# A change to a kernel

A Trainium2 kernel in Tile for eight cores. Each change is traced through the code before it is run; then its result is given, and at the end why.

## The kernel

This version passes the check below.

~~~python
from concourse import mybir
import concourse.bass as bass
AF = mybir.ActivationFunctionType
ALU = mybir.AluOpType
BF = mybir.dt.bfloat16
F32 = mybir.dt.float32
U32 = mybir.dt.uint32
RANKS = ("core_a", "core_b", "hbm")
NEG = -1.0e30
EPS = 1e-5
def input_shard_spec():
    return {"x": (RANKS, None, None), "ctx_1024": (RANKS, None, None)}
def kernel(tc, ins, outs):
    nc = tc.nc
    PE, ACT, DVE, POOL = nc.tensor, nc.scalar, nc.vector, nc.gpsimd
    PSUM = bass.MemoryType.PSUM
    out = outs[0]
    G = 2
    NB = 4
    xin = ins["x"][:, :, :].rearrange("b s d -> (b s) d")
    cin = ins["ctx_1024"][:, :, :].rearrange("b s d -> (b s) d")
    cst = tc.tile_pool(name="cst", bufs=1)
    wk = tc.tile_pool(name="wk", bufs=1)
    pacc = tc.tile_pool(name="pacc", bufs=1, space=PSUM)
    pS = tc.tile_pool(name="pS", bufs=4, space=PSUM)
    pW = tc.tile_pool(name="pW", bufs=1, space=PSUM)
    pM = tc.tile_pool(name="pM", bufs=2, space=PSUM)
    with cst as cst, wk as wk, pacc as pacc, pS as pS, pM as pM, pW as pW:
        ACT.preload_act_table_set("natural_log_exp_and_others")
        def W(name, shape=(128, 128)):
            return cst.tile(list(shape), BF, name=name)
        BQ, BK, BV, BO, BQ2, BK2, BV2, BO2, BG = range(9)
        brow = W("brow", (128, 9 * 128))
        x_sb = [W(f"x{g}", (128, 2, 128)) for g in range(G)]
        c_sb = W("c", (128, G, 2, 128))
        xr = W("xr", (128, G, 2, 128))
        def ldw(eng, name, key):
            t = W(name)
            eng.dma_start(out=t[:], in_=ins[key][:, :])
            return t
        def ldb(eng, k, key, n=128):
            eng.dma_start(out=brow[0:1, k * 128:k * 128 + n], in_=ins[key][0:n].unsqueeze(0))
        def nosync(inst, prev, why):
            tc.add_manual_dep(inst.ins, prev.ins.name, mybir.DependencyInfo(
                mybir.DependencyClass.NoSync, mybir.DependencyReason.DATA), reason=why)
        bc = W("bc", (128, 6))
        bcf = cst.tile([128, 6], F32, name="bcf")
        def ldc(eng, k, key):
            eng.dma_start(out=bc[:, k:k + 1], in_=ins[key][:].unsqueeze(1))
        sp = nc.sync
        sp.dma_start(out=x_sb[0][:], in_=xin[0:256, :].rearrange("(q p) d -> p q d", q=2))
        wq = ldw(sp, "wq", "L0_attn_Wq")
        wkk = ldw(sp, "wkk", "L0_attn_Wk")
        sp.dma_start(out=x_sb[1][:], in_=xin[256:512, :].rearrange("(q p) d -> p q d", q=2))
        wv = ldw(sp, "wv", "L0_attn_Wv")
        sp.dma_start(out=c_sb[:].rearrange("p g q d -> p (g q) d"), in_=cin.rearrange("(k p) d -> p k d", p=128))
        wk2 = ldw(sp, "wk2", "L0_xattn_Wk")
        wv2 = ldw(sp, "wv2", "L0_xattn_Wv")
        wq2 = ldw(sp, "wq2", "L0_xattn_Wq")
        wo2 = ldw(sp, "wo2", "L0_xattn_Wo")
        sp.dma_start(out=xr[:].rearrange("p g q d -> p g (q d)"), in_=xin.rearrange("(g p q) d -> p g (q d)", g=G, q=2))
        wo = ldw(sp, "wo", "L0_attn_Wo")
        ldb(sp, BO, "L0_attn_bo")
        sw = POOL
        ident = W("ident")
        DVE.memset(ident[:], 1.0)
        POOL.affine_select(out=ident[:], in_=ident[:], compare_op=ALU.is_equal, fill=0.0, base=0,
                           pattern=[[-1, 128]], channel_multiplier=1)
        m16 = cst.tile([128, 16], F32, name="m16")
        DVE.memset(m16[:], 1.0)
        POOL.affine_select(out=m16[:], in_=m16[:], compare_op=ALU.is_ge, fill=0.0, base=0,
                           pattern=[[-8, 16]], channel_multiplier=1)
        POOL.affine_select(out=m16[:], in_=m16[:], compare_op=ALU.is_ge, fill=0.0, base=7,
                           pattern=[[8, 16]], channel_multiplier=-1)
        cm = W("cm", (128, 2, 64))
        DVE.memset(cm[:], 0.0)
        pl_last = POOL.affine_select(out=cm[0:64], in_=cm[0:64], compare_op=ALU.is_ge, fill=NEG, base=0,
                                     pattern=[[0, 2], [-1, 64]], channel_multiplier=1)
        with tc.issue_after(pl_last.ins):
            ldc(sw, 0, "L0_attn_bq")
            ldc(sw, 1, "L0_attn_bk")
            rel = W("rel", (64, 8))
            sw.dma_start(out=rel[:], in_=ins["L0_attn_rel_key"][192:256, :])
            ldc(sw, 2, "L0_attn_bv")
            ldc(sw, 3, "L0_xattn_bk")
            ldc(sw, 4, "L0_xattn_bq")
            ldc(sw, 5, "L0_xattn_bv")
            ldb(sw, BO2, "L0_xattn_bo")
            w1 = W("w1", (128, 4, 128))
            sw.dma_start(out=w1[:], in_=ins["L0_ffn_W1"][:, :, :].rearrange("e r d -> (e r) d").rearrange("(c p) d -> p c d", p=128))
            wg = W("wg", (8, 128))
            sw.dma_start(out=wg[:], in_=ins["L0_ffn_Wg"][:, :])
            ldb(sw, BG, "L0_ffn_bg", 8)
            w2 = W("w2", (128, 8, 64))
            sw.dma_start(out=w2[:], in_=ins["L0_ffn_W2"][:, :, :].rearrange("e d r -> d e r"))
            iota8 = cst.tile([128, 8], F32, name="iota8")
            pl_last = POOL.iota(iota8[:], pattern=[[1, 8]], base=0, channel_multiplier=0, allow_small_or_imprecise_dtypes=True)
        e0 = W("e0", (128, 256))
        DVE.memset(e0[:], 0.0)
        DVE.memset(e0[0:1, :], 1.0)
        ones = W("ones", (128, 256))
        DVE.memset(ones[:], 1.0)
        mhalf = cst.tile([128, 2], F32, name="mhalf")
        DVE.memset(mhalf[:], -0.5)
        epsb = cst.tile([128, 1], F32, name="epsb")
        DVE.memset(epsb[:], EPS)
        m4 = cst.tile([128, 4], F32, name="m4")
        DVE.tensor_reduce(m4[:], m16[:].rearrange("p (t h) -> p h t", t=4), mybir.AxisListType.X, ALU.add)
        mask4 = W("mask4", (128, 4, 256))
        for h in range(4):
            DVE.tensor_scalar(mask4[:, h, :], ones[:], m4[:, h:h + 1], None, ALU.mult)
        vb = [[W(f"vb{a}{g}", (128, NB, 2, 4, 9)) for g in range(G)] for a in range(2)]
        for a in range(2):
            for g in range(G):
                DVE.memset(vb[a][g][:, :, :, :, 8:9], 1.0)
        rr = W("rr", (128, 192))
        DVE.memset(rr[:, 128:192], 0.0)
        relr = W("relr", (64, 2, 2, 2, 4, 8))
        DVE.memset(relr[:], 0.0)
        wps = pW.tile([128, 512], F32, name="wps")
        def warm(n, after=None, cols=128):
            for _ in range(n):
                i = PE.matmul(wps[:, 0:cols], e0[:, 0:128], ones[:, 0:cols], start=True, stop=True, skip_group_check=True)
                if after is not None:
                    nosync(i, after, "fills an idle gap")
        def build_rr(prev):
            for u in range(2):
                nosync(DVE.tensor_copy(relr[:, u, :, u, :, :], rel[:].unsqueeze(1).unsqueeze(1).broadcast_to([64, 2, 4, 8])),
                       prev, "rel lands later")
            nosync(DVE.tensor_copy(bcf[:, 0:2], bc[:, 0:2]), prev, "lands later")
            t = pM.tile([128, 512], F32, name="m")
            for u in range(2):
                PE.matmul(t[:, u * 64:(u + 1) * 64], relr[:, u].rearrange("p w u h d -> p (w u h d)"), ident[0:64, 0:64],
                          start=True, stop=True, skip_group_check=True)
            DVE.tensor_copy(rr[:, 0:128], t[:, 0:128])
        def tpose(dst, srcs, eng, view=None, add=None):
            n = len(srcs)
            w = srcs[0].shape[0]
            ps = pM.tile([128, 1024], BF, name="m")
            for k, s in enumerate(srcs):
                PE.transpose(ps[:, k * w:(k + 1) * w], s, ident[0:w, 0:w])
            src = ps[:, 0:n * w]
            if view is not None:
                src = view(src)
            if add is not None:
                DVE.tensor_scalar(dst, src, add, None, ALU.add)
            elif eng is ACT:
                ACT.copy(dst, src)
            else:
                DVE.tensor_copy(dst, src)
        def bias_lhs(k):
            return brow[0:1, k * 128:(k + 1) * 128]
        acc_t = pacc.tile([128, G, 2, 128], F32, name="acc")
        acc = [acc_t[:, g] for g in range(G)]
        def ln(src, g, tag):
            st = wk.tile([128, 2, 6], F32, name=f"st{tag}{g}")
            mv = wk.tile([128, 2, 2], F32, name=f"mv{tag}{g}")
            rs = wk.tile([128, 2], F32, name=f"rs{tag}{g}")
            xn = wk.tile([128, 2, 128], BF, name=f"xn{tag}{g}")
            for q in range(2):
                DVE.bn_stats(st[:, q, :], src[:, q, :])
            for q in range(2):
                DVE.bn_aggr(mv[:, q, :], st[:, q, :])
            if tag == "c":
                POOL.tensor_scalar(rs[:], mv[:, :, 1], EPS, None, ALU.add)
                POOL.tensor_tensor(rs[:], rs[:], mhalf[:], ALU.pow)
            else:
                ACT.activation(rs[:], mv[:, :, 1], AF.Ln, bias=epsb[:, 0:1])
                ACT.activation(rs[:], rs[:], AF.Exp, scale=-0.5)
            for q in range(2):
                LASTX[0] = DVE.tensor_scalar(xn[:, q, :], src[:, q, :], mv[:, q, 0:1], rs[:, q:q + 1], ALU.subtract, ALU.mult)
            return xn
        LASTX = [None]
        def tp_x(xn, g, tag):
            xt = wk.tile([128, 256], BF, name=f"xt{tag}{g}")
            tpose(xt[:], [xn[:, 0, :], xn[:, 1, :]], DVE)
            return xt[:]
        def k_proj(a, g, lhsT, srcT, bk):
            ps = pM.tile([128, 512], F32, name="m")
            PE.matmul(ps[:, 0:256], lhsT, srcT, start=True, stop=True)
            kt = wk.tile([128, NB, 64], BF, name=f"kt{a}{g}")
            ACT.activation(kt[:].rearrange("p b j -> p (b j)"), ps[:, 0:256], AF.Identity, bias=bcf[:, bk:bk + 1])
            return kt
        def v_proj(a, g, wmat, srcT):
            ps = pM.tile([128, 512], F32, name="m")
            for b in range(NB):
                for u in range(2):
                    PE.matmul(ps[u * 64:(u + 1) * 64, b * 64:(b + 1) * 64], srcT[:, b * 64:(b + 1) * 64],
                              wmat.rearrange("k (w u n) -> k w u n", w=2, u=2)[:, :, u, :], start=True,
                              stop=True, tile_position=(0, u * 64), skip_group_check=True)
            ACT.copy(vb[a][g][:, :, :, :, 0:8], ps[:, 0:256].rearrange("p (b w h d) -> p b w h d", b=NB, w=2, d=8))
        def q_proj(a, g, lhsT, srcT, bq):
            ps = pM.tile([128, 512], F32, name="m")
            PE.matmul(ps[:, 0:256], lhsT, srcT, start=True, stop=True)
            qs = wk.tile([128, 256], BF, name=f"qs{a}{g}")
            DVE.tensor_scalar(qs[:], ps[:, 0:256], bcf[:, bq:bq + 1], None, ALU.add)
            qm = wk.tile([128, 4, 256], BF, name=f"qm{a}{g}")
            DVE.tensor_tensor(qm[:], qs[:].unsqueeze(1).broadcast_to([128, 4, 256]), mask4[:], ALU.mult)
            return qm
        def new_pt(a, g):
            return wk.tile([128, 2, 4, NB, 64], BF, name=f"pt{a}{g}")
        def s2_mask(ih):
            ss = []
            for w in range(2):
                s = pS.tile([128, 4, NB, 32], F32, name="s")
                ss.append(s)
                PE.matmul(s[:].rearrange("p h b i -> p (h b) i"), cm[:].rearrange("p u j -> p (u j)"),
                          ident[:, ih * 32:(ih + 1) * 32].unsqueeze(1).broadcast_to([128, 16, 32]), start=True, stop=False, skip_group_check=True)
            return ss
        def s2_qk(ss, ih, qm, kt):
            for b in range(NB):
                c0 = b * 64 + ih * 32
                for w in range(2):
                    for u in range(2):
                        r0 = (w * 2 + u) * 32
                        PE.matmul(ss[w][u * 64:(u + 1) * 64, :, b, :], kt[r0:r0 + 32, b, :], qm[r0:r0 + 32, :, c0:c0 + 32],
                                  start=False, stop=False, tile_position=(r0, u * 64), skip_group_check=True)
        def s2_bias(ss, ih, qm, pt):
            for ii in range(32):
                i = ih * 32 + ii
                for w in range(2):
                    PE.matmul(ss[w][:, :, :, ii], rr[w * 64:(w + 1) * 64, 63 - i:191 - i],
                              qm[w * 64:(w + 1) * 64].rearrange("p h (b i) -> p h b i", b=NB)[:, :, :, i],
                              start=False, stop=(ii == 31), tile_position=(w * 64, 0), skip_group_check=True)
            for w in range(2):
                ACT.activation(pt[:, w, :, :, ih * 32:(ih + 1) * 32], ss[w][:], AF.Exp, scale=8 ** -0.5)
        def s5(bp, qm, kt, pt):
            qv = qm[:].rearrange("p h (q b i) -> p h b q i", q=2, b=NB)
            ss = [pS.tile([128, 4, 2, 64], F32, name="s") for w in range(2)]
            for x in range(2):
                for w in range(2):
                    for u in range(2):
                        r0 = (w * 2 + u) * 32
                        PE.matmul(ss[w][u * 64:(u + 1) * 64, :, x, :], kt[r0:r0 + 32, bp * 2 + x, :], qv[r0:r0 + 32, :, bp * 2 + x],
                                  start=True, stop=True, tile_position=(r0, u * 64), skip_group_check=True)
            for w in range(2):
                LAST[0] = ACT.activation(pt[:, w, :, bp * 2:bp * 2 + 2, :], ss[w][:], AF.Exp)
        LAST = [None]
        def av(a, g, pt):
            o = [pS.tile([128, 512], F32, name="s") for u in range(2)]
            for w in range(2):
                for b in range(NB):
                    for h in range(4):
                        for u in range(2):
                            bp, xx = b // 2, b % 2
                            c0 = ((bp * 2 + w) * 4 + h) * 9
                            PE.matmul(o[u][xx * 64:(xx + 1) * 64, c0:c0 + 9],
                                      pt[u * 64:(u + 1) * 64, w, h, b, :], vb[a][g][u * 64:(u + 1) * 64, b, w, h, :],
                                      start=True, stop=True, tile_position=(u * 64, xx * 64), skip_group_check=True)
            rz = wk.tile([128, 2, 4, 4], F32, name=f"rz{a}{g}")
            on = wk.tile([128, 4, 2, 4, 8], BF, name=f"on{a}{g}")
            for u in range(2):
                ov = o[u][:, 0:144].rearrange("p (k h n) -> p k h n", n=9, h=4)
                DVE.reciprocal(rz[:, u], ov[:, :, :, 8])
                DVE.tensor_tensor(on[:, :, u], ov[:, :, :, 0:8], rz[:, u].unsqueeze(3).broadcast_to([128, 4, 4, 8]), ALU.mult)
            return on
        def tp_o(a, g, on):
            ot = wk.tile([128, 256], BF, name=f"ot{a}{g}")
            ov2 = on[:].rearrange("p (bp w) u h d -> p bp (w u h d)", bp=2)
            bv = bcf[:, 2 + 3 * a:3 + 3 * a]
            if a == 0:
                tpose(ot[:], [ov2[:, 0, :], ov2[:, 1, :]], DVE, add=bv)
                return ot[:].rearrange("d (p q) -> d q p", q=2)
            tpose(ot[:].rearrange("d (q b i) -> d b q i", q=2, b=NB), [ov2[:, 0, :], ov2[:, 1, :]], DVE,
                  view=lambda s: s.rearrange("d (b q i) -> d b q i", q=2, b=NB), add=bv)
            return ot[:].rearrange("d (q p) -> d q p", q=2)
        def w_o(g, lhs, wo_):
            for q in range(2):
                PE.matmul(acc[g][:, q, :], lhs[:, q, :], wo_, start=False, stop=True, skip_group_check=True)
        def init_acc():
            PE.matmul(acc_t[:].rearrange("p g q d -> p (g q d)"), ident[:], xr[:].rearrange("p g q d -> p (g q d)"), start=True, stop=False, skip_group_check=True)
            PE.matmul(acc_t[:].rearrange("p g q d -> p (g q) d"), e0[0:1, 0:128], bias_lhs(BO).unsqueeze(1).broadcast_to([1, 4, 128]), start=False, stop=True, skip_group_check=True)
        def bias_o2(g):
            PE.matmul(acc[g], e0[0:1, 0:128], bias_lhs(BO2).unsqueeze(1).broadcast_to([1, 2, 128]), start=False, stop=True, skip_group_check=True)
        def tp_c(g):
            ct = wk.tile([128, 256], BF, name=f"ct{g}")
            tpose(ct[:], [c_sb[:, g, 0, :], c_sb[:, g, 1, :]], DVE)
            return ct[:]
        def late(inst):
            tc.add_manual_dep(inst.ins, LAST[0].ins.name, mybir.DependencyInfo(
                mybir.DependencyClass.NoSync, mybir.DependencyReason.DATA), reason="one table switch")
        def logits(g, xt):
            lg = pM.tile([128, 512], F32, name="m")
            for q in range(2):
                PE.matmul(lg[:, q * 8:q * 8 + 8], xt[:, q * 128:(q + 1) * 128], wgt[:], start=True, stop=False, skip_group_check=True)
                PE.matmul(lg[:, q * 8:q * 8 + 8], e0[0:1, 0:128], brow[0:1, BG * 128:BG * 128 + 8], start=False, stop=True, skip_group_check=True)
            ls = wk.tile([128, 2, 8], F32, name=f"ls{g}")
            DVE.tensor_copy(ls[:].rearrange("p q e -> p (q e)"), lg[:, 0:16])
            m8 = wk.tile([128, 2, 8], F32, name=f"m8{g}")
            ix = wk.tile([128, 2, 8], U32, name=f"ix{g}")
            for q in range(2):
                DVE.max(m8[:, q, :], ls[:, q, :])
            for q in range(2):
                DVE.max_index(ix[:, q, :], m8[:, q, :], ls[:, q, :])
            df = wk.tile([128, 2], F32, name=f"df{g}")
            DVE.tensor_tensor(df[:], m8[:, :, 0], m8[:, :, 1], ALU.subtract)
            th = wk.tile([128, 2], F32, name=f"th{g}")
            late(ACT.activation(th[:], df[:], AF.Tanh, scale=0.5))
            ixf = wk.tile([128, 2, 2], F32, name=f"ixf{g}")
            DVE.tensor_copy(ixf[:], ix[:, :, 0:2])
            eq = wk.tile([128, 4, 8], F32, name=f"eq{g}")
            DVE.tensor_tensor(eq[:], iota8[:].unsqueeze(1).broadcast_to([128, 4, 8]),
                              ixf[:].rearrange("p q k -> p (q k)").unsqueeze(2).broadcast_to([128, 4, 8]), ALU.is_equal)
            gw = wk.tile([128, 2, 2], F32, name=f"gw{g}")
            DVE.tensor_scalar(gw[:, :, 0], th[:], 1.0, None, ALU.add)
            DVE.tensor_scalar(gw[:, :, 1], th[:], -1.0, 1.0, ALU.mult, ALU.add)
            DVE.tensor_tensor(eq[:], eq[:], gw[:].rearrange("p q k -> p (q k)").unsqueeze(2).broadcast_to([128, 4, 8]), ALU.mult)
            gt = wk.tile([128, 2, 8], BF, name=f"gt{g}")
            eqv = eq[:].rearrange("p (q k) e -> p q k e", q=2)
            DVE.tensor_tensor(gt[:], eqv[:, :, 0, :], eqv[:, :, 1, :], ALU.add)
            return gt
        def hidden(g, xt):
            hs = wk.tile([128, 4, 256], BF, name=f"hs{g}")
            for ch in range(2):
                h = pS.tile([128, 512], F32, name="s")
                for k in range(2):
                    PE.matmul(h[:, k * 256:(k + 1) * 256], w1t[:, ch * 2 + k, :], xt[:], start=True, stop=True, skip_group_check=True)
                late(ACT.activation(hs[:, ch * 2:ch * 2 + 2, :].rearrange("p c t -> p (c t)"), h[:], AF.Gelu))
            return hs
        def gated(g, hs, gt):
            hg = wk.tile([128, 4, 256], BF, name=f"hg{g}")
            for ch in range(2):
                gp = pS.tile([128, 512], F32, name="s")
                for k in range(2):
                    for q in range(2):
                        c0 = k * 256 + q * 128
                        e = (ch * 2 + k) * 2
                        for z in range(2):
                            PE.matmul(gp[z * 64:(z + 1) * 64, c0:c0 + 128], gt[:, q, e + z:e + z + 1].broadcast_to([128, 64]), ident[:],
                                      start=True, stop=True, tile_position=(0, z * 64), skip_group_check=True)
                DVE.tensor_tensor(hg[:, ch * 2:ch * 2 + 2, :].rearrange("p c t -> p (c t)"),
                                  hs[:, ch * 2:ch * 2 + 2, :].rearrange("p c t -> p (c t)"), gp[:], ALU.mult)
            return hg
        def w_2(g, hg, c):
            for q in range(2):
                PE.matmul(acc[g][:, q, :], hg[:, c, q * 128:(q + 1) * 128], w2t[:, c, :], start=False, stop=(c == 3), skip_group_check=True)
        def send(g):
            ACT.copy(res[g][:], acc[g])
            incs.append(cc.remote_dma_broadcast_einops(every[g][:].rearrange("p r q d -> p r (q d)"), res[g][:].rearrange("p q d -> p (q d)"),
                                                       remote_sem=cc.sems[g], repeat="R p f -> S p R f"))
        res = [wk.tile([128, 2, 128], BF, name=f"res{g}") for g in range(G)]
        every = [wk.tile([128, 8, 2, 128], BF, name=f"every{g}") for g in range(G)]
        incs = []
        PEE = mybir.EngineType.PE
        with tc.collective(replica_groups=[list(range(8))], shared_outs=[e[:] for e in every], sems=G) as cc, \
                tc.manual_schedule(engines={PEE}):
            warm(18, cols=256)
            xn = [ln(x_sb[g], g, "a") for g in range(G)]
            xa = tp_x(xn[0], 0, "a")
            build_rr(LASTX[0])
            warm(8)
            qA = q_proj(0, 0, wq[:], xa, 0)
            kA = k_proj(0, 0, wkk[:], xa, 1)
            xb = tp_x(xn[1], 1, "a")
            v_proj(0, 0, wv[:], xa)
            warm(8)
            m0 = s2_mask(0)
            s2_qk(m0, 0, qA, kA)
            qB = q_proj(0, 1, wq[:], xb, 0)
            pA = new_pt(0, 0)
            s2_bias(m0, 0, qA, pA)
            m1 = s2_mask(1)
            s2_qk(m1, 1, qA, kA)
            kB = k_proj(0, 1, wkk[:], xb, 1)
            v_proj(0, 1, wv[:], xb)
            s2_bias(m1, 1, qA, pA)
            DVE.tensor_copy(bcf[:, 2:6], bc[:, 2:6])
            wx = W("wx", (128, 4, 128))
            tpose(wx[:].rearrange("p a b -> p (a b)"), [wk2[:], wv2[:], wq2[:], wo2[:]], DVE)
            m0 = s2_mask(0)
            s2_qk(m0, 0, qB, kB)
            onA = av(0, 0, pA)
            pB = new_pt(0, 1)
            s2_bias(m0, 0, qB, pB)
            init_acc()
            otA = tp_o(0, 0, onA)
            cA = tp_c(0)
            w_o(0, otA, wo[:])
            xnA = ln(acc[0], 0, "b")
            m1 = s2_mask(1)
            s2_qk(m1, 1, qB, kB)
            s2_bias(m1, 1, qB, pB)
            kA = k_proj(1, 0, wx[:, 0, :], cA, 3)
            v_proj(1, 0, wx[:, 1, :], cA)
            xa = tp_x(xnA, 0, "b")
            bias_o2(0)
            cB = tp_c(1)
            qA = q_proj(1, 0, wx[:, 2, :], xa, 4)
            onB = av(0, 1, pB)
            kB = k_proj(1, 1, wx[:, 0, :], cB, 3)
            pA = new_pt(1, 0)
            s5(0, qA, kA, pA)
            otB = tp_o(0, 1, onB)
            s5(1, qA, kA, pA)
            w_o(1, otB, wo[:])
            xnB = ln(acc[1], 1, "b")
            v_proj(1, 1, wx[:, 1, :], cB)
            w1t = W("w1t", (128, 4, 128))
            tpose(w1t[:].rearrange("p a b -> p (a b)"), [w1[:, c, :] for c in range(4)], ACT)
            w2t = W("w2t", (128, 4, 128))
            tpose(w2t[:].rearrange("p a b -> p (a b)"), [w2[:].rearrange("p e r -> p (e r)")[:, c * 128:(c + 1) * 128] for c in range(4)], ACT)
            wgt = W("wgt", (128, 8))
            tpose(wgt[:], [wg[:]], ACT)
            onA = av(1, 0, pA)
            xb = tp_x(xnB, 1, "b")
            bias_o2(1)
            qB = q_proj(1, 1, wx[:, 2, :], xb, 4)
            otA = tp_o(1, 0, onA)
            w_o(0, otA, wx[:, 3, :])
            xnA = ln(acc[0], 0, "c")
            warm(6)
            pB = new_pt(1, 1)
            s5(0, qB, kB, pB)
            s5(1, qB, kB, pB)
            pl = ACT.preload_act_table_set("gelu_and_others")
            late(pl)
            LAST[0] = pl
            warm(8)
            xa = tp_x(xnA, 0, "c")
            warm(4)
            gtA = logits(0, xa)
            hA = hidden(0, xa)
            onB = av(1, 1, pB)
            warm(8)
            otB = tp_o(1, 1, onB)
            warm(4)
            w_o(1, otB, wx[:, 3, :])
            xnB = ln(acc[1], 1, "c")
            hgA = gated(0, hA, gtA)
            for c in range(4):
                w_2(0, hgA, c)
            send(0)
            warm(10)
            xb = tp_x(xnB, 1, "c")
            warm(4)
            gtB = logits(1, xb)
            hB = hidden(1, xb)
            warm(16)
            hgB = gated(1, hB, gtB)
            for c in range(4):
                w_2(1, hgB, c)
            send(1)
            for g in range(G):
                cc.wait_inc(cc.sems[g], incs[g], acquire=[every[g][:]])
                nc.sync.dma_start(
                    out=out[:, :, :].rearrange("b s d -> (b s) d").rearrange("(r g p q) d -> g p r (q d)", r=8, g=G, q=2)[g],
                    in_=every[g][:].rearrange("p r q d -> p r (q d)"))
~~~

## The check

Each version is built for the chip and then run in the instruction-level simulator with its race detector on. The run must end, and the outputs must be finite and agree with the reference within bounds. A version can fail by a data race, a semaphore race, a deadlock, NaN or inf, wrong values, a read of memory that it has not written, or a refusal by the build. The simulator fills memory that was never written with NaN and refuses most reads of bytes that still belong to an earlier tile. Tile gives a tile its slot at its first write; tiles of one tag take their slots in the order in which the code first writes them, while other ready work may be reordered; a deadlock over slots is found when the kernel is built. The race detector takes semaphore waits and drains, with what follows from them, as order. Queue order serves between TensorE's matmuls and transposes, except in the row-tile case below; on another engine it does not order a compute instruction's write after an earlier compute instruction's read, whatever the distance. It also counts as data races, when nothing orders them, two engines on one PSUM bank and 32-partition quadrant, reads included; two matmuls from different row tiles of one tiling mode into one bank and quadrant; and two Pool instructions in which different Q7 cores both read or both write the same 16 partitions, the cores being counted from each operand's start partition. A wait on an engine's compute instruction covers its earlier compute instructions. Most reads of SBUF or PSUM bytes last written under another tensor's name are refused, padding included.

## Change 1, to the kernel above

~~~diff
--- before.py
+++ after.py
@@ -51,8 +51,10 @@
         sp.dma_start(out=x_sb[0][:], in_=xin[0:256, :].rearrange("(q p) d -> p q d", q=2))
         wq = ldw(sp, "wq", "L0_attn_Wq")
         wkk = ldw(sp, "wkk", "L0_attn_Wk")
+        ldc(sp, 0, "L0_attn_bq")
         sp.dma_start(out=x_sb[1][:], in_=xin[256:512, :].rearrange("(q p) d -> p q d", q=2))
         wv = ldw(sp, "wv", "L0_attn_Wv")
+        ldc(sp, 1, "L0_attn_bk")
         sp.dma_start(out=c_sb[:].rearrange("p g q d -> p (g q) d"), in_=cin.rearrange("(k p) d -> p k d", p=128))
         wk2 = ldw(sp, "wk2", "L0_xattn_Wk")
         wv2 = ldw(sp, "wv2", "L0_xattn_Wv")
@@ -77,8 +79,6 @@
         pl_last = POOL.affine_select(out=cm[0:64], in_=cm[0:64], compare_op=ALU.is_ge, fill=NEG, base=0,
                                      pattern=[[0, 2], [-1, 64]], channel_multiplier=1)
         with tc.issue_after(pl_last.ins):
-            ldc(sw, 0, "L0_attn_bq")
-            ldc(sw, 1, "L0_attn_bk")
             rel = W("rel", (64, 8))
             sw.dma_start(out=rel[:], in_=ins["L0_attn_rel_key"][192:256, :])
             ldc(sw, 2, "L0_attn_bv")
@@ -127,7 +127,6 @@
             for u in range(2):
                 nosync(DVE.tensor_copy(relr[:, u, :, u, :, :], rel[:].unsqueeze(1).unsqueeze(1).broadcast_to([64, 2, 4, 8])),
                        prev, "rel lands later")
-            nosync(DVE.tensor_copy(bcf[:, 0:2], bc[:, 0:2]), prev, "lands later")
             t = pM.tile([128, 512], F32, name="m")
             for u in range(2):
                 PE.matmul(t[:, u * 64:(u + 1) * 64], relr[:, u].rearrange("p w u h d -> p (w u h d)"), ident[0:64, 0:64],
@@ -334,7 +333,7 @@
         def w_2(g, hg, c):
             for q in range(2):
                 PE.matmul(acc[g][:, q, :], hg[:, c, q * 128:(q + 1) * 128], w2t[:, c, :], start=False, stop=(c == 3), skip_group_check=True)
-        def send(g):
+        def send(g, cc):
             ACT.copy(res[g][:], acc[g])
             incs.append(cc.remote_dma_broadcast_einops(every[g][:].rearrange("p r q d -> p r (q d)"), res[g][:].rearrange("p q d -> p (q d)"),
                                                        remote_sem=cc.sems[g], repeat="R p f -> S p R f"))
@@ -342,27 +341,27 @@
         every = [wk.tile([128, 8, 2, 128], BF, name=f"every{g}") for g in range(G)]
         incs = []
         PEE = mybir.EngineType.PE
-        with tc.collective(replica_groups=[list(range(8))], shared_outs=[e[:] for e in every], sems=G) as cc, \
-                tc.manual_schedule(engines={PEE}):
-            warm(18, cols=256)
+        with tc.manual_schedule(engines={PEE}):
+            warm(13, cols=256)
             xn = [ln(x_sb[g], g, "a") for g in range(G)]
+            nosync(DVE.tensor_copy(bcf[:, 0:2], bc[:, 0:2]), LASTX[0], "lands later")
             xa = tp_x(xn[0], 0, "a")
-            build_rr(LASTX[0])
-            warm(8)
+            warm(3)
             qA = q_proj(0, 0, wq[:], xa, 0)
             kA = k_proj(0, 0, wkk[:], xa, 1)
+            v_proj(0, 0, wv[:], xa)
             xb = tp_x(xn[1], 1, "a")
-            v_proj(0, 0, wv[:], xa)
-            warm(8)
+            build_rr(LASTX[0])
             m0 = s2_mask(0)
+            init_acc()
+            qB = q_proj(0, 1, wq[:], xb, 0)
+            kB = k_proj(0, 1, wkk[:], xb, 1)
+            v_proj(0, 1, wv[:], xb)
             s2_qk(m0, 0, qA, kA)
-            qB = q_proj(0, 1, wq[:], xb, 0)
             pA = new_pt(0, 0)
             s2_bias(m0, 0, qA, pA)
             m1 = s2_mask(1)
             s2_qk(m1, 1, qA, kA)
-            kB = k_proj(0, 1, wkk[:], xb, 1)
-            v_proj(0, 1, wv[:], xb)
             s2_bias(m1, 1, qA, pA)
             DVE.tensor_copy(bcf[:, 2:6], bc[:, 2:6])
             wx = W("wx", (128, 4, 128))
@@ -372,7 +371,6 @@
             onA = av(0, 0, pA)
             pB = new_pt(0, 1)
             s2_bias(m0, 0, qB, pB)
-            init_acc()
             otA = tp_o(0, 0, onA)
             cA = tp_c(0)
             w_o(0, otA, wo[:])
@@ -426,22 +424,23 @@
             warm(4)
             w_o(1, otB, wx[:, 3, :])
             xnB = ln(acc[1], 1, "c")
-            hgA = gated(0, hA, gtA)
-            for c in range(4):
-                w_2(0, hgA, c)
-            send(0)
-            warm(10)
-            xb = tp_x(xnB, 1, "c")
-            warm(4)
-            gtB = logits(1, xb)
-            hB = hidden(1, xb)
-            warm(16)
-            hgB = gated(1, hB, gtB)
-            for c in range(4):
-                w_2(1, hgB, c)
-            send(1)
-            for g in range(G):
-                cc.wait_inc(cc.sems[g], incs[g], acquire=[every[g][:]])
-                nc.sync.dma_start(
-                    out=out[:, :, :].rearrange("b s d -> (b s) d").rearrange("(r g p q) d -> g p r (q d)", r=8, g=G, q=2)[g],
-                    in_=every[g][:].rearrange("p r q d -> p r (q d)"))
+            with tc.collective(replica_groups=[list(range(8))], shared_outs=[e[:] for e in every], sems=G) as cc:
+                hgA = gated(0, hA, gtA)
+                for c in range(4):
+                    w_2(0, hgA, c)
+                send(0, cc)
+                warm(10)
+                xb = tp_x(xnB, 1, "c")
+                warm(4)
+                gtB = logits(1, xb)
+                hB = hidden(1, xb)
+                warm(16)
+                hgB = gated(1, hB, gtB)
+                for c in range(4):
+                    w_2(1, hgB, c)
+                send(1, cc)
+                for g in range(G):
+                    cc.wait_inc(cc.sems[g], incs[g], acquire=[every[g][:]])
+                    nc.sync.dma_start(
+                        out=out[:, :, :].rearrange("b s d -> (b s) d").rearrange("(r g p q) d -> g p r (q d)", r=8, g=G, q=2)[g],
+                        in_=every[g][:].rearrange("p r q d -> p r (q d)"))
~~~

### Trace

1. The hunks in order.
 a. `ldc(sp, 0, ...)` and `ldc(sp, 1, ...)` join the SP queue and leave the Pool queue; they write `bc[:, 0:1]` and `bc[:, 1:2]`.
 b. `build_rr` loses its copy into `bcf[:, 0:2]`.
 c. `send` takes `cc` as a parameter.
 d. `tc.collective` moves from the top of the body to after the last `ln(acc[1], 1, "c")`, now nested inside `tc.manual_schedule`.
 e. The warm counts change; the `bcf` copy reappears after the two `ln` calls. `v_proj(0, 0)` precedes the second `tp_x`, `build_rr` follows it, and `init_acc`, `qB`, `kB` and `v_proj(0, 1)` move between `s2_mask(0)` and `s2_qk`.
 f. The tail is indented under the collective.

2. Bias DMAs: are they legal from SP? The Trainium skill's DMA page limits casting DMAs to GpSimd. `bc` is BF. The kept line `ldb(sp, BO, "L0_attn_bo")` already moves a bias into a BF tile from SP, and `ldw(sp, ...)` does so for matrices, so the inputs arrive as bf16. The shape is [128, 1] on both sides, 128 elements of 2 bytes; 128 partitions give 8 per engine, far below 65,535 descriptors. `ldc`, `bc` and `sp` are all bound before the first call. Columns 0 to 5 remain disjoint bytes, two now from SP and four from Pool. The page mentions read-modify-write under 512 B; it does not say that neighbouring SBUF bytes are lost by it, and by byte ranges no two writers meet.

3. Who writes `bcf[:, 0:2]` before `q_proj(0, 0)` reads `bcf[:, 0:1]`? The line `nosync(DVE.tensor_copy(bcf[:, 0:2], bc[:, 0:2]), LASTX[0], "lands later")` is traced before `tp_x` and before both projections. At that point `LASTX[0]` is the second `tensor_scalar` of g=1, an instruction that exists on the same engine. The copy reads `bc`, so Tile adds the wait on the two DMAs. DVE reads column 0 in `q_proj`, ACT reads column 1 in `k_proj`, both after the write by tracked dependency. The later copy into columns 2 to 5 touches other bytes. Nothing is read unwritten.

4. The PSUM total: `acc` 1 bank, `pS` 4, `pW` 1, `pM` 2, eight in all, unchanged.
 `pM` tag `m`, in the new first-write order over two slots: xa, qA, kA, vA, xb, rr, qB, kB, vB. Can a slot wait close a cycle with the fixed PE order? kA waits for xa's copy to SBUF, which qA needs anyway. Each later tile waits only until one of the two slots is free, so for readers of tiles before it: qA's DVE reader, which needs the `bcf` copy, which needs DMAs that wait for no PE work; kA's ACT reader, which needs the same copy; vA's ACT copy; xb's copy, which qB needs as its own input; rr's copy, whose `rel` comes by a Pool DMA independent of PE; qB's DVE evacuation; kB's ACT reader. Each wait points to an earlier PE instruction plus evacuations; no cycle forms.

5. Could DVE order make one? The `bcf` copy and the two `relr` copies sit behind `LASTX[0]` only. `LASTX[0]` depends on `x_sb`, `bn_*` and the ACT Ln/Exp pair, none of which needs PE. DVE work that needs PE, such as xa's copy, needs only transposes already placed. The `rr[:, 0:128]` copy needs PE up to `build_rr`, and that needs earlier copies only. This closes.

6. `pS` tag `s`: m0 takes two slots, m1 two, then the second m0 waits for the Exp reads of the first. The order of `pS` allocations is the old one: nothing inserted between `s2_mask(0)` and `s2_qk` uses tag `s`. The mask opens its group with `start=True`, and the inserted matmuls write `acc` and `m` banks, so no zero region overlaps m0. The PSUM page ties bit clearing to the bank, and no shared bank exists here.

7. `init_acc` moves ahead. `acc_t` is 2·2·128 fp32 = 2048 B, one bank. Its first matmul has `start=True`, N=512, K=128 over `xr`; the second adds `BO` with `start=False`. Is anything written to that bank earlier that the clear would lose? The first `w_o(0, ...)` still comes later, as do `bias_o2` and the first `ln(acc[0])`. So bits are cleared once and later writes accumulate. `xr` and `BO` are late in the SP queue, so PE may stall there, yet those loads depend on nothing PE produces: time only. The pair itself, a 128-row matmul then a one-row one, keeps its adjacency; the preceding matmul goes to an `s` bank, the following to an `m` bank.

8. `qB` and `kB` are computed before A's scores. `qs01`, `qm01`, `kt01` and `vb[0][1]` have distinct names from A's tiles with `bufs=1`, so early writes overwrite nothing live. `kA` and `qA` are rebound only after `s2_qk(m1, 1, qA, kA)`; the Python names resolve. `rr` is complete before the first `s2_bias`, since `build_rr` still precedes it.

9. The warm blocks write `wps`, read by nobody; `e0` and `ones` are memset by DVE before. Fewer of them changes timing only.

10. The collective opens late. Might a peer write `every[g]` before this core enters? `every0` and `every1` are separate names in `wk` with one slot each, so no earlier tile of that pool shares the slot under the same tag. Entry, ready signals, `send`, `wait_inc` and `acquire` all remain in the block. `cc` now exists when `send(g, cc)` runs, and `incs` gets entries 0 and 1 before the loop uses them. Each core enters after local work needing no peer, so the ready exchange has no cross-core cycle. Whether the builder accepts a collective opened within `manual_schedule` is in lines not printed; the printed code already ran `send` and `wait_inc` under both contexts.

11. Crossing the boundary: `hA`, `gtA` and `xnB` are produced before and read inside; they are tracked tiles. `late` in `logits(1)` and `hidden(1)` names `pl`, traced earlier on the same ACT engine, so the edge points backwards. `res[g]` is written inside and sent inside.

12. Weighing: no step found unordered bytes, a reset accumulation, an unwritten read or a slot cycle. The riskiest change is the nested late collective; the line `with tc.collective(...) as cc:` still encloses every remote write and its `wait_inc(..., acquire=[every[g][:]])`. The riskiest new read is `bcf`, closed by its copy standing before `q_proj`. The forecast is a pass, with a residue for the nesting.

Verdict before the run: it passes the check (chance of passing: 84 in 100).

### Result

The version passed the check.

## Why change 1 passed

A near version read memory that it had not written, or went out of bounds:

~~~text
concourse.bass_interp.WorkerFailure: Worker process crashed during simulation: 1 (exit code 1), 2 (exit code 1), 3 (exit code 1), 4 (exit code 1), 5 (exit code 1), 6 (exit code 1), 7 (exit code 1), 8 (exit code 1)
Worker 1 raised RuntimeError: Attempt to read data for sbuf tensor bcf_119 (id: 12) accessed memory that's uninitialized
(The other workers' errors are in this exception's `raised`, and on stderr.)
~~~

From that version to this one:

~~~diff
--- before.py
+++ after.py
@@ -128,5 +128,4 @@
                 nosync(DVE.tensor_copy(relr[:, u, :, u, :, :], rel[:].unsqueeze(1).unsqueeze(1).broadcast_to([64, 2, 4, 8])),
                        prev, "rel lands later")
-            nosync(DVE.tensor_copy(bcf[:, 0:2], bc[:, 0:2]), prev, "lands later")
             t = pM.tile([128, 512], F32, name="m")
             for u in range(2):
@@ -346,4 +345,5 @@
             warm(13, cols=256)
             xn = [ln(x_sb[g], g, "a") for g in range(G)]
+            nosync(DVE.tensor_copy(bcf[:, 0:2], bc[:, 0:2]), LASTX[0], "lands later")
             xa = tp_x(xn[0], 0, "a")
             warm(3)
~~~

The riskiest place was `bcf[:, 0:2]`. Tile tracks dependencies in the order in which the code traces instructions, so a reader traced before the writer gets no edge to it. This follows from the code and the message together.

In the near version the copy into `bcf[:, 0:2]` stands inside `build_rr`. In the order of change 1, `build_rr(LASTX[0])` comes after `qA = q_proj(0, 0, ...)` and `kA = k_proj(0, 0, ...)`. Those read `bcf[:, 0:1]` and `bcf[:, 1:2]`, which nothing earlier writes. The run stopped with "sbuf tensor bcf_119 (id: 12) accessed memory that's uninitialized". The message does not name the reader; likely it is one of these two.

The passing version puts `nosync(DVE.tensor_copy(bcf[:, 0:2], bc[:, 0:2]), LASTX[0], "lands later")` before `xa = tp_x(xn[0], 0, "a")`, ahead of both readers, so both depend on it. In the kernel before the change, `build_rr` stood ahead of `q_proj`, and that protected the same reads.

`rr` stays safe with `build_rr` late: its first reader is `s2_bias(m0, 0, qA, pA)`, traced afterwards. The early `init_acc` opens the `acc` bank before any other write to it.

On a chip. No chip run of this version is shown, and a pass in the simulator leaves that open.

The trace in hindsight. Step 3 decided it: it asked who writes `bcf[:, 0:2]` before `q_proj` and quoted the moved copy. Step 4's first-write order recounts correctly, as do its eight banks and the 2048 bytes of `acc`. Step 2 inferred the bf16 inputs from kept SP loads; the pass settles that the build takes these loads. Step 10 left open a collective inside `manual_schedule`; the pass settles that too. Step 9 is right that fewer warm matmuls change no value.

To carry over. When a helper that also initialises a buffer is moved later in a Tile kernel, check that every reader of that buffer is still traced after its write, since a reader traced first gets no dependency on it.
